# A change to a kernel

A Trainium2 kernel in raw Bass. Each change is traced through the code before it is run; then its result is given, and at the end why.

## The inputs

From the reference program:

~~~python
kernel_name = 'mk_vit_tower_d2_tok_img4096_r4_0674cf'
~~~

The reference program's inputs, by name, type and shape:

~~~text
x: float32 [16, 128, 64, 2]
L0_tok_log_dt: float32 [128]
L0_tok_B: float32 [128, 64, 2]
L0_tok_inv_A_real: float32 [128, 64]
L0_tok_A_imag: float32 [128, 64]
L0_attn_Wq: float32 [1024, 1024]
L0_attn_Wk: float32 [1024, 256]
L0_attn_Wv: float32 [1024, 256]
L0_attn_Wo: float32 [1024, 1024]
L0_ffn_route_w: float32 [8, 1024]
L0_ffn_A: float32 [8, 16, 1024]
L0_ffn_Bw: float32 [8, 1024, 16]
L1_ffn_W_base: float32 [1024, 1024]
L1_ffn_b_base: float32 [1024]
L1_ffn_enc0: float32 [32, 1024]
L1_ffn_enc1: float32 [8, 1024]
L1_ffn_coefs0: float32 [3, 1024, 32]
L1_ffn_coefs1: float32 [3, 1024, 8]
L1_ffn_mask0: bool [3, 1024, 32]
L1_ffn_mask1: bool [3, 1024, 8]
~~~

## The kernel

This version passes the check below. Parts that the changes do not touch are left out, as marked.

~~~python
import math
from contextlib import ExitStack
import numpy as np
import concourse.bass as bass
from concourse import mybir
DEBUG = None
FLAG_FROM = 0.0
F32 = mybir.dt.float32
BF16 = mybir.dt.bfloat16
F32R = mybir.dt.float32r
U32 = mybir.dt.uint32
U8 = mybir.dt.uint8
# ... lines 13 to 15 left out
P = 128
C, T, N = 16, 128, 64
L = 1024
KC = L // P
HEADS, KV, DH = 32, 8, 32
GRP = HEADS // KV
NQKV = L + 2 * KV * DH
# ... lines 23 to 28 left out
LB = 128
LA = L // LB
HC = 8
NCH = T // HC
def s4d_phase(nc, d, cst, s4d_out, qbuf, wload):
    ctx = ExitStack()
    with ctx:
        sb = lambda name, shape, dt=F32: ctx.enter_context(nc.sbuf_tensor(name, shape, dt))
        sem = lambda name: ctx.enter_context(nc.semaphore(name))
# ... lines 38 to 40 left out
        xT = sb("xT", [P, T, C])
# ... lines 42 to 63 left out
        ps = ctx.enter_context(nc.psum_tensor("ps", [P, 8, 512], F32))
# ... lines 65 to 71 left out
        with nc.Block() as block:
# ... lines 73 to 97 left out
            def _(dve):
# ... lines 99 to 168 left out
                def turns(i):
# ... lines 170 to 177 left out
                    V.tensor_tensor(chunk, chunk, rnd[:, :], ALU.subtract).then_inc(s_a1, 1)
# ... lines 179 to 183 left out
                def mix(i):
                    for par in range(2):
# ... lines 186 to 193 left out
                        V.tensor_tensor(Qd[:, par, :, :], Q[:, bass.ds(q_at(k), HC), :], Ed[:, par, :, :], ALU.mult).then_inc(s_qd, 1)
# ... lines 195 to 215 left out
            def _(pe):
                pe.wait_ge(d_cst, 16 * len(cst))
# ... lines 218 to 253 left out
            def _(act):
                A = nc.scalar.activation
                act.wait_ge(d_par, 64)
                A(dt[:, :], logdt[:, :], ACT.Exp)
                A(Ar[:, :], invA[:, :], ACT.Exp).then_inc(s_exp1, 1)
# ... lines 259 to 261 left out
                A(dec[:, :, :], dec[:, :, :], ACT.Exp).then_inc(s_exp2, 1)
# ... lines 263 to 265 left out
                A(ang[:, :, :, :], ang[:, :, :, :], ACT.Sin, scale=TWO_PI).then_inc(s_sin, 1)
                bank = [0]
                def ev(dst, nb):
                    act.wait_ge(s_tr, bank[0] + 1)
                    A(dst, ps[:, bank[0] % 8, 0:nb * P].rearrange("p (k t) -> p k t", t=P), ACT.Copy).then_inc(s_ev, 1)
# ... lines 271 to 278 left out
                with act.Fori(0, NCH) as i:
                    act.wait_ge(s_turn, i + 1)
                    chunk = Q[:, bass.ds(q_at(i), HC), :]
                    A(chunk, chunk, ACT.Sin, scale=TWO_PI).then_inc(s_qs, 1)
# ... lines 283 to 290 left out
                def stage(i):
                    for par in range(2):
                        if not (isinstance(i, int) and i == 0):
                            act.wait_ge(d_st[par], 16 * i)
                        for q in range(HC // 4):
                            act.wait_ge(s_mm, 4 * i + 2 * par + q + 1)
                            A(ST[:, par, q * 512:(q + 1) * 512], ps[:, par * 2 + q, :], ACT.Copy).then_inc(s_st, 1)
# ... lines 298 to 308 left out
def attention_phase(nc, d, cst, s4d_out, HO, wraw, d_w):
    ctx = ExitStack()
    with ctx:
        sb = lambda name, shape, dt=F32: ctx.enter_context(nc.sbuf_tensor(name, shape, dt))
        sem = lambda name: ctx.enter_context(nc.semaphore(name))
        ident, nhalf, eps = cst["ident"], cst["nhalf"], cst["eps"]
        h3 = HO[:, :].rearrange("p (c l) -> p c l", l=L)
# ... lines 316 to 319 left out
        whi = sb("whi", [P, KC, NQKV], F32R); wlo = sb("wlo", [P, KC, NQKV], F32R)
        xn = sb("xn", [P, L]); xhi = sb("xhi", [P, KC, T], F32R); xlo = sb("xlo", [P, KC, T], F32R)
# ... lines 322 to 327 left out
        ps = ctx.enter_context(nc.psum_tensor("ps1", [P, 8, 512], F32))
        B_R, B_Q, B_S, B_PT, B_PV = 0, 2, 4, 6, 7
        KVD = KV * DH
        FREE = C - KC * NQKV // L
        d_c = sem("d_c"); d_h = sem("d_h")
        s_ln = sem("s_ln"); s_mv = sem("s_mv"); s_rs = sem("s_rs"); s_xn = sem("s_xn"); s_zero = sem("s_zero")
        s_tr = sem("s_tr1"); s_rev = sem("s_rev"); s_qkv = sem("s_qkv"); s_rp = sem("s_rp"); s_qk = sem("s_qk"); s_vn = sem("s_vn"); s_v = sem("s_v")
        s_tx = sem("s_tx"); s_txe = sem("s_txe"); s_xlo = sem("s_xlo")
        s_whi = sem("s_whi"); s_wlo = [sem("s_wlo0"), sem("s_wlo1")]
        s_sc = sem("s_sc"); s_mx = sem("s_mx"); s_nmx = sem("s_nmx"); s_exp = sem("s_exp"); s_rc = sem("s_rc"); s_pn = sem("s_pn"); s_pt = sem("s_pt")
        s_pte = sem("s_pte"); s_pv = sem("s_pv"); s_pve = sem("s_pve")
        def wait(eng, s, i, per, extra):
            if late_enough(i, per, extra):
                eng.wait_ge(s, count(i, per, extra))
        with nc.Block() as block:
            @block.sync
            def _(sp):
                for t, name in ((mask, "mask"), (identb, "identb"), (cosr, "cosr"), (sinr, "sinr")):
                    sp.dma_start(t[:, :], d[name]).then_inc(d_c, 16)
                def load(c):
                    sp.dma_start(h3[:, bass.ds(c, 1), :].rearrange("p o (a b) -> p (o a) b", b=LB),
                                 s4d_out[bass.ds(c, 1), :, :, :].rearrange("o a t b -> t (o a) b")).then_inc(d_h, 16)
                load(0)
                with sp.Fori(1, FREE) as c:
                    sp.wait_ge(d_h, c * 16)
                    load(c)
                for j in range(2):
                    sp.wait_ge(s_wlo[j], 3)
                with sp.Fori(FREE, C) as c:
                    sp.wait_ge(d_h, c * 16)
                    load(c)
                sp.wait_ge(d_h, C * 16)
            def low_parts(eng, ops, j):
                for m in range(3):
                    k, n = slice(4 * j, 4 * j + 4), slice(m * 512, m * 512 + 512)
                    eng.wait_ge(s_whi, 2 * m + j + 1)
                    ops.tensor_tensor(wlo[:, k, n], wraw[:, k, n], whi[:, k, n].bitcast(F32), ALU.subtract).then_inc(s_wlo[j], 1)
# ... lines 365 to 384 left out
                def body(i, ahead):
                    rope(i, 0)
                    if ahead:
                        norm(i + 1)
                    rope(i, 1)
                    rope(i, 2)
# ... lines 391 to 397 left out
            def _(dve):
                V = nc.vector
                dve.wait_ge(d_c, 64)
                def stats(i):
                    dve.wait_ge(d_h, (i + 1) * 16)
                    V.bn_stats(st[:, 0, :], h3[:, bass.ds(i, 1), 0:512])
                    V.bn_stats(st[:, 1, :], h3[:, bass.ds(i, 1), 512:1024]).then_inc(s_ln, 1)
# ... lines 405 to 407 left out
                def normalise(i):
                    dve.wait_ge(s_rs, i * 2 + 2)
                    wait(dve, s_tx, i, 2, 0)
                    V.tensor_scalar(xn[:, :], h3[:, bass.ds(i, 1), :], mv[:, 0:1], rs[:, 0:1], ALU.subtract, ALU.mult).then_inc(s_xn, 1)
                def rope(i, m):
# ... lines 413 to 415 left out
                    src = ps[:, B_Q + m % 2, 0:w].rearrange("p (h e) -> p h e", e=DH)
# ... lines 417 to 422 left out
                    for half in range(2):
                        other = slice((1 - half) * 16, (1 - half) * 16 + 16)
                        own = slice(half * 16, half * 16 + 16)
# ... lines 426 to 428 left out
                def low_x(i):
                    wait(dve, s_qkv, i, 3, 0)
                    for half in range(2):
                        dve.wait_ge(s_txe, i * 2 + half + 1)
                        w = slice(4 * half, 4 * half + 4)
                        V.tensor_tensor(xlo[:, w, :].rearrange("p k t -> p (k t)"), ps[:, B_R + half, :],
                                        xhi[:, w, :].rearrange("p k t -> p (k t)").bitcast(F32), ALU.subtract).then_inc(s_xlo, 1)
# ... lines 436 to 439 left out
                def maxima(i, g):
                    dve.wait_ge(s_sc, i * NG + g + 1)
                    V.tensor_reduce(mx[:, g % 2, :], ps[:, B_S + g % 2, :].rearrange("p (h k) -> p h k", k=T), AX.X, ALU.max).then_inc(s_mx, 1)
# ... lines 443 to 451 left out
                def body(i, first, second, ahead):
                    for s in range(NG + 2):
                        if second and 1 <= s <= NG:
                            probabilities(i - 1, s - 1)
                        if second and s < NG:
                            maxima(i - 1, s)
                        if first and s == NG + 1:
                            rope(i, 2)
                        if first and s == 2:
                            rope(i, 0)
                        if ahead and s == 4:
                            stats(i + 1)
                        if ahead and s == 5:
                            normalise(i + 1)
                        if first and s == 6:
                            rope(i, 1)
                    if ahead:
                        low_x(i + 1)
                    if first:
                        values(i)
# ... lines 472 to 482 left out
            def _(pe):
                M = nc.tensor.matmul
# ... lines 485 to 506 left out
                def project(i, steps, split):
                    for step in steps:
# ... lines 509 to 517 left out
                        if split and k % 4 == 0:
                            pe.wait_ge(s_wlo[k // 4], m + 1)
# ... lines 520 to 525 left out
                def scores(i, g):
# ... lines 527 to 531 left out
                    M(out, qT[:, g // 4, g % 4, :], kT[:, g // 4, :, :].rearrange("p j t -> p (j t)"), start=False, stop=True).then_inc(s_sc, 1)
# ... lines 533 to 538 left out
                def values(i, g):
# ... lines 540 to 543 left out
                    M(ps[:, B_PV, :], Vt[:, (g // 4) * P:(g // 4 + 1) * P], pT[:, g % 2, :], start=True, stop=True).then_inc(s_pv, 1)
                STEPS = [0, 4, 8, 10, 12, 14, 16, 18, 20, 24, 24]
                def body(i, first, second, ahead):
                    for s in range(NG + 2):
                        if second and s >= 2:
                            probsT(i - 1, s - 2)
                        if second and s < NG and s > 0:
                            scores(i - 1, s)
                        if first:
                            project(i, range(STEPS[s], STEPS[s + 1]), not second)
                        if second and s == 0:
                            scores(i - 1, 0)
                        if first and s == NG + 1:
                            transpose_qk(i, 1, ahead)
                        if second and s >= 2:
                            values(i - 1, s - 2)
                        if first and s == NG:
                            transpose_qk(i, 0, ahead)
                    if ahead:
                        transpose_x(i + 1, False)
                    if first:
                        transpose_qk(i, 2, ahead)
                pe.wait_ge(d_c, 64)
# ... lines 567 to 569 left out
                with pe.Fori(2, C - 1) as i:
# ... lines 571 to 574 left out
            def _(act):
                A = nc.scalar.activation
                def evict_x(i):
                    wait(act, s_qkv, i, 3, 0)
                    for half in range(2):
                        act.wait_ge(s_tx, i * 2 + half + 1)
                        A(xhi[:, 4 * half:4 * half + 4, :].rearrange("p k t -> p (k t)"), ps[:, B_R + half, :], ACT.Copy).then_inc(s_txe, 1)
                def high_parts():
                    act.wait_ge(d_w, 48)
                    for m in range(3):
                        for j in range(2):
                            k, n = slice(4 * j, 4 * j + 4), slice(m * 512, m * 512 + 512)
                            A(whi[:, k, n], wraw[:, k, n], ACT.Copy).then_inc(s_whi, 1)
                def evict_qk(i, m):
                    act.wait_ge(s_tr, i * 3 + m + 1)
                    if m == 0:
                        wait(act, s_sc, i, NG, 0)
                        for jj in range(4):
                            rows = slice(32 * jj, 32 * jj + 32)
                            A(kT[rows, :, jj, :], ps[rows, B_R, 0:2 * T].rearrange("p (j t) -> p j t", t=T), ACT.Copy).then_inc(s_rev, 1)
                    else:
                        A(qT[:, m - 1, :, :].rearrange("p g t -> p (g t)"), ps[:, B_R + m % 2, :], ACT.Copy).then_inc(s_rev, 1)
                def exps(i, g):
                    act.wait_ge(s_nmx, i * NG + g + 1)
                    wait(act, s_pt, i, NG, g - 1)
                    for j in range(4):
                        last = A(pr[:, g % 2, j, :], ps[:, B_S + g % 2, j * T:(j + 1) * T], ACT.Exp, bias=mx[:, g % 2, j:j + 1], scale=SCALE,
                                 accum_out=rsum[:, g % 2, j:j + 1])
                    last.then_inc(s_exp, 1)
                def evict_pT(i, g):
                    act.wait_ge(s_pt, i * NG + g + 1)
                    wait(act, s_pv, i, NG, g - 1)
                    A(pT[:, g % 2, :], ps[:, B_PT, :], ACT.Copy).then_inc(s_pte, 1)
                def outputs(i, g):
                    act.wait_ge(s_pv, i * NG + g + 1)
                    for jj in range(4):
                        rows = slice(32 * jj, 32 * jj + 32)
                        last = A(h3[rows, bass.ds(i, 1), g * T:(g + 1) * T], ps[rows, B_PV, jj * T:(jj + 1) * T], ACT.Copy)
                    last.then_inc(s_pve, 1)
                def body(i, first, second, ahead):
                    for s in range(NG + 2):
                        if second and s >= 2:
                            evict_pT(i - 1, s - 2)
                        if first and s == NG + 1:
                            evict_qk(i, 0)
                        if second and s >= 3:
                            outputs(i - 1, s - 3)
                        if second and s < NG:
                            exps(i - 1, s)
                        if first and s == NG + 1:
                            evict_qk(i, 1)
                    if second:
                        outputs(i - 1, NG - 1)
                    if ahead:
                        evict_x(i + 1)
                    if first:
                        evict_qk(i, 2)
                act.wait_ge(s_zero, 1)
                high_parts()
                evict_x(0)
                body(0, True, False, True)
                body(1, True, True, True)
                with act.Fori(2, C - 1) as i:
# ... lines 638 to 644 stand in the diff
        sem = lambda name: ctx.enter_context(nc.semaphore(name))
        ident, eps, nhalf = cst["ident"], cst["eps"], cst["nhalf"]
        h3 = HO[:, :].rearrange("p (c l) -> p c l", l=L)
# ... lines 648 to 661 stand in the diff
        def wait(eng, s, i, per, extra):
            if late_enough(i, per, extra):
                eng.wait_ge(s, count(i, per, extra))
# ... lines 665 to 679 stand in the diff
                load(0)
                with sp.Fori(1, C) as c:
# ... lines 682 to 693 stand in the diff
                    pool.wait_ge(s_mv, i + 1)
                    nc.gpsimd.tensor_tensor(ve[:, :], mv[:, 1:2], eps[:, :], ALU.add).then_inc(s_rs, 1)
                    pool.wait_ge(s_rs, i * 2 + 1)
                    nc.gpsimd.tensor_tensor(rs[:, :], ve[:, :], nhalf[:, :], ALU.pow).then_inc(s_rs, 1)
                with pool.Fori(0, C - 1) as i:
                    body(i, True)
                body(C - 1, False)
# ... lines 701 to 706 stand in the diff
                    if half == 0:
                        dve.wait_ge(d_h, i * 16 + 16)
                    dve.wait_ge(s_wo, i * 2 + half + 1)
                    if half == 0:
                        dve.wait_ge(s_oc, i + 1)
                    V.tensor_tensor(h3[:, bass.ds(i, 1), w], ps[:, B_O + half, :], h0[:, w], ALU.add).then_inc(s_res, 1)
                def stats(i):
                    dve.wait_ge(s_res, i * 2 + 2)
                    V.tensor_copy(nop[:, 1:2], eps[:, :])
                    for half in range(2):
                        last = V.bn_stats(st[:, half, :], h3[:, bass.ds(i, 1), half * 512:half * 512 + 512])
# ... lines 718 to 721 left out
                def normalise(i):
                    dve.wait_ge(s_rs, i * 2 + 2)
                    wait(dve, s_tn, i, 2, 0)
                    V.tensor_scalar(xn[:, :], h3[:, bass.ds(i, 1), :], mv[:, 0:1], rs[:, 0:1], ALU.subtract, ALU.mult).then_inc(s_xn, 1)
# ... lines 726 to 733 left out
                    V.tensor_copy(atf[:, :], at[:, 0:1]).then_inc(s_top, 1)
                    dve.wait_ge(s_top, i * 4 + 3)
                    V.tensor_scalar(rw[:, :], iota8[:, :], atf[:, 0:1], top[:, 0:1], ALU.is_equal, ALU.mult).then_inc(s_top, 1)
                    dve.wait_ge(s_top, i * 4 + 4)
                    V.tensor_tensor(wh[:, :, :], ra[:, E:EA].rearrange("p (e r) -> p e r", r=R),
                                    rw[:, :].unsqueeze(2).to_broadcast([P, E, R]), ALU.mult).then_inc(s_wh, 1)
                def finish(i):
                    for half in range(2):
                        w = slice(half * 512, half * 512 + 512)
                        dve.wait_ge(s_up, i * 2 + half + 1)
                        o = h3[:, bass.ds(i, 1), w]
                        V.tensor_tensor(o, ps[:, B_UP + half, :], o, ALU.add).then_inc(s_out, 1)
                def body(i, first, second):
                    if second:
                        choose(i - 1)
                    if first:
                        residual(i, 0)
                        residual(i, 1)
                        stats(i)
                    if second:
                        finish(i - 1)
                    if first:
                        normalise(i)
                body(0, True, False)
                with dve.Fori(1, C) as i:
                    body(i, True, True)
                body(C, False, True)
            @block.tensor
            def _(pe):
                M = nc.tensor.matmul
                pe.wait_ge(d_c, 16 * (3 + KC))
                for k in range(KC):
                    nc.tensor.transpose(ps[:, k, 0:E], route[:, k * P:(k + 1) * P], ident[0:E, 0:E])
                    nc.tensor.transpose(ps[:, k, E:EA], down[:, k * P:(k + 1) * P], ident[:, :]).then_inc(s_str, 1)
                for k in range(KC):
                    pe.wait_ge(s_sev, k + 1)
                    nc.tensor.transpose(ps[:, k, 0:P], upr[:, k, :, :].rearrange("p e r -> p (e r)"), ident[:, :]).then_inc(s_str, 1)
                pe.wait_ge(s_sev, 2 * KC)
                def transposes(done, bank, src, half):
# ... lines 773 to 785 stand in the diff
                        pe.wait_ge(s_xn, i)
                        for half in range(2):
                            wait(pe, s_out, i, 2, half - 3)
                            transposes(s_tn, B_TN, xn, half)
                        pe.wait_ge(s_tne, i * 2)
                        wait(pe, s_rae, i, 1, -1)
                        for k in range(KC):
# ... lines 793 to 805 stand in the diff
                            M(ps[:, B_UP + half, :], whT[:, :], up[:, half * 512:half * 512 + 512], start=True, stop=True).then_inc(s_up, 1)
                body(0, True, False)
                body(1, True, True)
                with pe.Fori(2, C) as i:
                    body(i, True, True)
                body(C, False, True)
# ... lines 812 to 824 stand in the diff
                            act.wait_ge(s_tn, (i - 1) * 2 + half + 1)
                            A(xT[:, 4 * half:4 * half + 4, :].rearrange("p k t -> p (k t)"), ps[:, B_TN + half, :], ACT.Copy).then_inc(s_tne, 1)
                        act.wait_ge(s_ra, i)
                        wait(act, s_wh, i, 1, -1)
                        A(ra[:, :], ps[:, B_RA, 0:EA], ACT.Copy).then_inc(s_rae, 1)
# ... lines 830 to 839 stand in the diff
TOP = int(math.log(L))
NV = 4
def correlation_phase(nc, d, cst, HO, vals, idxs, means, rstds):
    ctx = ExitStack()
    with ctx:
        sb = lambda name, shape, dt=F32: ctx.enter_context(nc.sbuf_tensor(name, shape, dt))
        sem = lambda name: ctx.enter_context(nc.semaphore(name))
        ident, eps, nhalf = cst["ident"], cst["eps"], cst["nhalf"]
        h3 = HO[:, :].rearrange("p (c l) -> p c l", l=L)
        fwd = sb("fwd", [P, 4, 2, K2])
        signs = sb("signs", [1, K2]); nyq = sb("nyq", [P, 2, 1])
        invE = sb("invE", [P, 2, K2 + 1]); invX = sb("invX", [1, K2 + 1]); invO = sb("invO", [P, 2, K2])
        y = sb("y", [P, L]); ev = sb("ev", [P, K1 + 1]); od = sb("od", [P, K1 + 1]); fold = sb("fold", [P, 2, 4, K2])
        foldT = sb("foldT", [P, 8, TG * T])
        sqr = sb("sqr", [P, 2, TG * T]); sqi = sb("sqi", [P, 4, TG * T]); power = sb("power", [P, 4, TG * T])
# ... lines 855 to 857 left out
        ps = ctx.enter_context(nc.psum_tensor("ps4", [P, 8, 512], F32))
        B_T, B_F, B_E, B_O = 0, 2, 6, 7
        d_c = sem("d_c4")
        s_ln = sem("s_ln4"); s_mv = sem("s_mv4"); s_rs = sem("s_rs4"); s_y = sem("s_y4"); s_keep = sem("s_keep"); s_ev = sem("s_ev4")
        s_fe = sem("s_fe"); s_od = sem("s_od"); s_fo = sem("s_fo"); s_t = sem("s_t4"); s_te = sem("s_te4"); s_f = sem("s_f4"); s_sq = sem("s_sq")
        s_pw = sem("s_pw"); s_inv = sem("s_inv"); s_even = sem("s_even"); s_corr = sem("s_corr"); s_mid = sem("s_mid"); s_max = sem("s_max"); s_idx = sem("s_idx")
        s_kv = sem("s_kv")
        def wait(eng, s, i, per, extra):
            if late_enough(i, per, extra):
                eng.wait_ge(s, count(i, per, extra))
        back = lambda t, hi, n: t[:, hi:hi - n:-1]
        with nc.Block() as block:
            @block.sync
            def _(sp):
                for t, name in ((fwd, "fwd"), (signs, "signs"), (nyq, "nyq"), (invE, "invE"), (invX, "invX"), (invO, "invO")):
                    sp.dma_start(t[tuple([slice(None)] * len(t.shape))], d[name]).then_inc(d_c, 16)
            @block.gpsimd
            def _(pool):
                G = nc.gpsimd
                def norm(t):
# ... lines 878 to 882 left out
                    G.tensor_copy(rstds[:, bass.ds(t, 1)], rs[:, :])
                    G.tensor_copy(means[:, bass.ds(t, 1)], mv[:, 0:1]).then_inc(s_keep, 1)
                def odd(t, k):
                    pool.wait_ge(s_y, t + 1)
                    wait(pool, s_fo, t, 3, 0)
                    G.tensor_tensor(od[:, 1:K1], y[:, 1:K1], back(y, L - 1, K1 - 1), ALU.subtract).then_inc(s_od, 1)
                    pool.wait_ge(s_od, t + 1)
                    wait(pool, s_t, t, 2, -2)
                    G.tensor_tensor(fold[:, k % 2, 1, 1:K2], od[:, 1:K2], back(od, K1 - 1, K2 - 1), ALU.subtract).then_inc(s_fo, 1)
# ... lines 892 to 899 left out
                def keep(t, k):
                    pool.wait_ge(s_idx, t + 1)
                    G.tensor_copy(vals[:, bass.ds(t, 1), :], vt[:, k % 2, :])
                    G.tensor_copy(idxs[:, bass.ds(t, 1), :], it[:, k % 2, :]).then_inc(s_kv, 1)
                def body(g, first, second):
                    for k in range(TG):
                        if first:
                            norm(g * TG + k)
                            odd(g * TG + k, k)
                        if second and k >= 1:
                            keep((g - 1) * TG + k - 1, k - 1)
                    if second:
                        keep((g - 1) * TG + TG - 1, TG - 1)
                    if first:
                        powers(g)
                body(0, True, False)
                body(1, True, True)
                with pool.Fori(2, C // TG) as g:
# ... lines 918 to 920 left out
            def _(dve):
                V = nc.vector
                def fold_tile(t, k):
# ... lines 924 to 933 left out
                    V.tensor_scalar(y[:, :], h3[:, bass.ds(t, 1), :], mv[:, 0:1], rs[:, 0:1], ALU.subtract, ALU.mult).then_inc(s_y, 1)
# ... lines 935 to 956 left out
                def body(g, first, second):
                    for k in range(TG):
                        if first:
                            fold_tile(g * TG + k, k)
                        if second and k >= 1:
                            largest((g - 1) * TG + k - 1, k - 1)
                    if second:
                        largest((g - 1) * TG + TG - 1, TG - 1)
# ... lines 965 to 970 left out
            def _(pe):
                M = nc.tensor.matmul
# ... lines 973 to 981 left out
                def forward(g):
                    pe.wait_ge(s_te, (g + 1) * 2 * TG)
                    for j in range(4):
                        odd, mc = divmod(j, 2)
                        cols = slice(mc * P, (mc + 1) * P)
                        for part in range(2):
                            wait(pe, s_sq, g, 8, 2 * j + part - 3)
                            out = ps[:, B_F + 2 * (j % 2) + part, :]
                            src = 2 * odd + part
# ... lines 991 to 998 left out
                def inverse(t, k):
# ... lines 1000 to 1003 left out
                    M(ps[:, B_E, 0:K2 + 1], sqi[0:1, 0, rows], invX[0:1, :], start=False, stop=True).then_inc(s_inv, 1)
# ... lines 1005 to 1008 left out
                pe.wait_ge(d_c, 96)
                def body(g, first, second):
                    for k in range(TG):
                        if first:
                            transposes(g * TG + k, k)
                        if second:
                            if k == 0:
                                pe.wait_ge(s_pw, g * 4)
                            inverse((g - 1) * TG + k, k)
                    if first:
                        forward(g)
# ... lines 1020 to 1025 left out
            def _(act):
                A = nc.scalar.activation
                def body(g, first, second):
                    for k in range(TG):
                        if first:
                            t = g * TG + k
                            if k == 0:
                                wait(act, s_f, g, 8, 0)
                            for half in range(2):
                                act.wait_ge(s_t, t * 2 + half + 1)
                                A(foldT[:, 4 * half:4 * half + 4, k * T:(k + 1) * T], ps[:, B_T + half, :].rearrange("p (q t) -> p q t", t=T),
                                  ACT.Copy).then_inc(s_te, 1)
                        if second:
                            u = (g - 1) * TG + k
                            act.wait_ge(s_inv, u * 2 + 1)
                            wait(act, s_corr, u, 1, 0)
                            A(even[:, :], ps[:, B_E, 0:K2 + 1], ACT.Copy).then_inc(s_even, 1)
                    if first:
                        for j in range(4):
                            for part in range(2):
                                act.wait_ge(s_f, g * 8 + 2 * j + part + 1)
                                if part == 0:
                                    wait(act, s_pw, g, 4, j - 1)
                                elif j == 0:
                                    wait(act, s_inv, g, 2 * TG, 0)
                                dst = sqi[:, j, :] if part else sqr[:, j % 2, :]
                                A(dst, ps[:, B_F + 2 * (j % 2) + part, :], ACT.Square).then_inc(s_sq, 1)
# ... lines 1053 to 1057 left out
def shift_phase(nc, d, cst, HO, vals, idxs, means, rstds, scale, shift):
    ctx = ExitStack()
    with ctx:
        sb = lambda name, shape, dt=F32: ctx.enter_context(nc.sbuf_tensor(name, shape, dt))
        sem = lambda name: ctx.enter_context(nc.semaphore(name))
        ident = cst["ident"]
        h3 = HO[:, :].rearrange("p (c l) -> p c l", l=L)
# ... lines 1065 to 1070 left out
        ps = ctx.enter_context(nc.psum_tensor("ps5", [P, 512], F32))
        s = sem("s_chain5"); s_d = sem("s_diff"); s_e = sem("s_exp5"); s_f = sem("s_flag"); s_ft = sem("s_flagT"); s_r = sem("s_roll")
        with nc.Block() as block:
# ... lines 1074 to 1082 left out
            def _(dve):
# ... lines 1084 to 1091 left out
                V.tensor_tensor(ex[:, :, :], v, v[:, :, 0:1].to_broadcast([P, C, NV]), ALU.subtract).then_inc(s_d, 1)
# ... lines 1093 to 1128 left out
                with dve.If(general > 0):
# ... lines 1130 to 1145 left out
                    with dve.Fori(0, C) as t:
# ... lines 1147 to 1149 left out
                        V.tensor_scalar(y[:, :], tile, means[:, bass.ds(t, 1)], rstds[:, bass.ds(t, 1)], ALU.subtract, ALU.mult).then_inc(s_r, 1)
                        with dve.Fori(0, 2 * NV) as q:
# ... lines 1152 to 1164 left out
                            V.scalar_tensor_tensor(tile, ra[:, :], wv[:, bass.ds(t, 1), bass.ds(q, 1)], tile, ALU.mult, ALU.add).then_inc(s_r, 1)
                    V.memset(scale[:, :], 1.0)
                    V.memset(shift[:, :], 0.0)
def fourier_weights_phase(nc, d, cst, weff):
    ctx = ExitStack()
    with ctx:
        sb = lambda name, shape, dt=F32: ctx.enter_context(nc.sbuf_tensor(name, shape, dt))
        sem = lambda name: ctx.enter_context(nc.semaphore(name))
# ... lines 1173 to 1178 left out
        ps = ctx.enter_context(nc.psum_tensor("ps6", [P, 8, 512], F32))
        d_co = sem("d_co"); d_ba = [sem(f"d_ba{k}") for k in range(2)]; d_wb = [sem(f"d_wb{k}") for k in range(2)]; d_en = sem("d_en")
        s_c = sem("s_c6"); s_ws = sem("s_ws"); s_wf = sem("s_wf"); s_wfe = sem("s_wfe"); s_w = sem("s_w6"); s_we = sem("s_we6")
        s_ba = sem("s_ba")
        with nc.Block() as block:
            @block.sync
            def _(sp):
# ... lines 1186 to 1195 left out
                for k in range(2):
                    if k:
                        sp.wait_ge(s_w, KC)
                    sp.dma_start(wb[:, :, :], d["L1_ffn_W_base"][:, k * L // 2:(k + 1) * L // 2].rearrange("(k p) n -> p k n", p=P)).then_inc(d_wb[k], 16)
            @block.vector
            def _(dve):
                V = nc.vector
                dve.wait_ge(d_co, 64 * KC)
# ... lines 1204 to 1209 left out
            def _(pe):
                M = nc.tensor.matmul
# ... lines 1212 to 1237 left out
            def _(act):
                A = nc.scalar.activation
                act.wait_ge(s_wf, 1)
                A(wf[:, :].rearrange("p (h n) -> p h n", h=2), ps[0:RR, 0:2, :], ACT.Copy, scale=0.5).then_inc(s_wfe, 1)
                for n in range(2 * KC):
                    dc, half = divmod(n, 2)
                    act.wait_ge(s_w, n + 1)
                    A(weff[:, dc, half * 512:(half + 1) * 512], ps[:, 2 + n % 4, :], ACT.Copy).then_inc(s_we, 1)
def output_phase(nc, d, cst, HO, scale, shift, weff, out):
    ctx = ExitStack()
    with ctx:
        sb = lambda name, shape, dt=F32: ctx.enter_context(nc.sbuf_tensor(name, shape, dt))
        sem = lambda name: ctx.enter_context(nc.semaphore(name))
# ... lines 1251 to 1253 left out
        h3 = sb("h3", [P, 2, L]); xn = sb("xn7", [P, L]); xT = sb("xT7", [P, 2, KC, T]); hb = sb("hb", [P, 2, L]); o = sb("o7", [P, 2, L])
        st = sb("st7", [P, 2, 6]); mv = sb("mv7", [P, 2]); ve = sb("ve7", [P, 1]); rs = sb("rs7", [P, 1]); nop = sb("nop7", [P, 4])
        ps = ctx.enter_context(nc.psum_tensor("ps7", [P, 8, 512], F32))
        d_b = sem("d_b7"); d_out = [sem("d_out0"), sem("d_out1")]
        s_h = sem("s_h7"); s_ln = sem("s_ln7"); s_mv = sem("s_mv7"); s_rs = sem("s_rs7"); s_xn = sem("s_xn7"); s_hb = sem("s_hb7")
        s_t = sem("s_t7"); s_te = sem("s_te7"); s_mm = sem("s_mm7"); s_o = sem("s_o7")
        def wait(eng, s, i, per, extra):
            if late_enough(i, per, extra):
                eng.wait_ge(s, count(i, per, extra))
# ... lines 1263 to 1268 left out
        with nc.Block() as block:
            @block.sync
            def _(sp):
                sp.dma_start(bias[:, :], d["L1_ffn_b_base"].rearrange("(a n) -> a n", a=1).to_broadcast([P, L])).then_inc(d_b, 16)
                def store(i):
                    for p in range(2):
                        sp.wait_ge(s_o, i * 4 + 2 * p + 2)
                        sp.dma_start(out[bass.ds(i * 2 + p, 1), :, :].rearrange("o t l -> t (o l)"), o[:, p, :]).then_inc(d_out[p], 16)
# ... lines 1277 to 1281 left out
            def _(pool):
                G = nc.gpsimd
                pool.wait_ge(d_b, 16)
                def body(i):
                    for p in range(2):
                        pool.wait_ge(s_mv, i * 2 + p + 1)
                        G.tensor_tensor(ve[:, :], mv[:, 1:2], eps[:, :], ALU.add).then_inc(s_rs, 1)
                        pool.wait_ge(s_rs, i * 4 + 2 * p + 1)
                        G.tensor_tensor(rs[:, :], ve[:, :], nhalf[:, :], ALU.pow).then_inc(s_rs, 1)
                        wait(pool, s_o, i, 4, 2 * p - 2)
                        G.tensor_tensor(hb[:, p, :], h3[:, p, :], bias[:, :], ALU.add).then_inc(s_hb, 1)
                pairs(pool, body, NP - 1)
            @block.vector
            def _(dve):
                V = nc.vector
                def norm(i, p):
# ... lines 1298 to 1310 left out
                    V.tensor_scalar(xn[:, :], h3[:, p, :], mv[:, 0:1], rs[:, 0:1], ALU.subtract, ALU.mult).then_inc(s_xn, 1)
# ... lines 1312 to 1320 left out
                def body(i):
                    if isinstance(i, int) and i == 0:
                        norm(0, 0)
                        norm(0, 1)
                        return
                    if isinstance(i, int) and i == NP:
                        add(NP - 1, 0)
                        add(NP - 1, 1)
                        return
                    for p in range(2):
                        add(i - 1, p)
                        norm(i, p)
# ... lines 1333 to 1338 left out
            def _(pe):
                M = nc.tensor.matmul
# ... lines 1341 to 1348 left out
                def product(i, p):
                    pe.wait_ge(s_te, i * 4 + 2 * p + 2)
                    for half in range(2):
                        wait(pe, s_o, i, 4, 2 * p + half - 3)
                        for k in range(KC):
                            last = M(ps[:, 4 + 2 * p + half, :], xT[:, p, k, :], weff[:, k, half * 512:half * 512 + 512], start=(k == 0), stop=(k == KC - 1))
                        last.then_inc(s_mm, 1)
                transposes(0, 0)
                def body(i, more):
                    transposes(i, 1)
                    product(i, 0)
                    if more:
                        transposes(i + 1, 0)
                    product(i, 1)
                body(0, True)
                with pe.Fori(1, NP - 1) as i:
# ... lines 1365 to 1367 left out
            def _(act):
                def body(i):
                    for p in range(2):
                        wait(act, s_mm, i, 4, 2 * p - 2)
                        for half in range(2):
                            act.wait_ge(s_t, i * 4 + 2 * p + half + 1)
                            nc.scalar.activation(xT[:, p, 4 * half:4 * half + 4, :].rearrange("p k t -> p (k t)"), ps[:, 2 * p + half, :], ACT.Copy).then_inc(s_te, 1)
                pairs(act, body, NP - 1)
def constants():
# ... lines 1377 to 1381 left out
    pos = np.arange(T, dtype=np.float32)
# ... lines 1383 to 1393 left out
    c["mask"] = np.tile(np.where(np.tril(np.ones((T, T), bool)), 0.0, -1e30).astype(np.float32), (1, GRP)).astype(bf16)
# ... lines 1395 to 1423 left out
def build(nc, d, out, s4d_out):
    ctx = ExitStack()
    with ctx:
        sb = lambda name, shape, dt=F32: ctx.enter_context(nc.sbuf_tensor(name, shape, dt))
        cst = {"ident": sb("ident", [P, P]), "iota_b": sb("iota_b", [P, LB]), "quarter": sb("quarter", [P, 1]), "avec": sb("avec", [P, LA]),
               "eps": sb("eps", [P, 1]), "nhalf": sb("nhalf", [P, 1])}
        H = sb("H", [P, C * L])
        with nc.semaphore("d_w") as d_w:
            wraw = H[:, C * L - KC * NQKV:].rearrange("p (k n) -> p k n", n=NQKV)
            def wload(sp):
                at = 0
                for name in ("L0_attn_Wk", "L0_attn_Wv", "L0_attn_Wq"):
                    w = d[name].shape[1]
                    sp.dma_start(wraw[:, :, at:at + w], d[name].rearrange("(k p) n -> p k n", p=P)).then_inc(d_w, 16)
                    at += w
# ... lines 1439 to 1448 stand in the diff
        shift_phase(nc, d, cst, H, vals, idxs, means, rstds, scale, shift)
        weff = sb("weff", [P, KC, L])
        fourier_weights_phase(nc, d, cst, weff)
        output_phase(nc, d, cst, H, scale, shift, weff, out)
        if DEBUG in ("B1", "B2"):
            with nc.semaphore("dbg") as dbg, nc.Block() as block:
                @block.sync
                def _(sp):
                    sp.dma_start(out.rearrange("c t l -> t c l"), H[:, :].rearrange("p (c l) -> p c l", l=L)).then_inc(dbg, 16)
                    sp.wait_ge(dbg, 16)
            return
def kernel(**inputs):
# ... lines 1461 to 1469 left out
    kind = "ExternalOutput" if DEBUG == "A" else "Internal"
    s4d_out = nc.dram_tensor("s4d_out", [C, LA, T, LB], F32, kind=kind).ap()
    out = nc.dram_tensor("out", [C, T, L], F32, kind="ExternalOutput").ap()
    build(nc, aps, out, s4d_out)
    r = _run(nc, [arrays], core_ids=[0])
    return r.results[0]["out"]
~~~

## The check

Each version is built for the chip and then run in the instruction-level simulator with its race detector on. The run must end, and the outputs must be finite and agree with the reference within bounds. A version can fail by a data race, a semaphore race, a deadlock, NaN or inf, wrong values, a read of memory that it has not written, or a refusal by the build. The simulator fills memory that was never written with NaN and refuses most reads of bytes that still belong to an earlier tile.

## Change 1, to the kernel above

~~~diff
--- before.py
+++ after.py
@@ -638,7 +638,7 @@
                     body(i, True, True, True)
                 body(C - 1, True, True, False)
                 body(C, False, True, False)
-def lora_phase(nc, d, cst, s4d_out, HO, wo, adapt, up):
+def lora_phase(nc, d, cst, s4d_out, HO, adapt, up):
     ctx = ExitStack()
     with ctx:
         sb = lambda name, shape, dt=F32: ctx.enter_context(nc.sbuf_tensor(name, shape, dt))
@@ -648,14 +648,17 @@
         EA = E + E * R
         down = sb("down", [P, L]); route = sb("route", [E, L]); upr = sb("upr", [P, KC, E, R])
         iota8 = sb("iota8", [P, E])
-        h0 = sb("h0", [P, L]); oc = sb("oc", [P, L]); xn = sb("xn2", [P, L]); xT = sb("xT2", [P, KC, T])
+        h0 = sb("h0", [P, L])
+        wo = sb("wo", [P, KC, L]); whi = sb("wohi", [P, KC, L], F32R); wlo = sb("wolo", [P, KC, L], F32R)
+        ohi = sb("ohi", [P, L], F32R); olo = sb("olo", [P, L], F32R)
+        xn = sb("xn2", [P, L]); xT = sb("xT2", [P, KC, T])
         st = sb("st2", [P, 2, 6]); mv = sb("mv2", [P, 2]); ve = sb("ve3", [P, 1]); rs = sb("rs2", [P, 1]); nop = sb("nop2", [P, 4])
         ra = sb("ra", [P, EA]); top = sb("top", [P, 8]); at = sb("at", [P, 8], U32); atf = sb("atf", [P, 1])
         rw = sb("rw", [P, E]); wh = sb("wh", [P, E, R]); whT = sb("whT", [P, T])
         ps = ctx.enter_context(nc.psum_tensor("ps2", [P, 8, 512], F32))
         B_O, B_TN, B_UP, B_RA, B_WH = 2, 4, 4, 6, 7
         d_c = sem("d_c2"); d_wo = sem("d_wo"); d_h = sem("d_h2")
-        s_str = sem("s_str"); s_sev = sem("s_sev")
+        s_str = sem("s_str"); s_sev = sem("s_sev"); s_whi = sem("s_wohi"); s_wlo = [sem("s_wolo0"), sem("s_wolo1")]; s_ohi = sem("s_ohi")
         s_oc = sem("s_oc"); s_to = sem("s_to"); s_toe = sem("s_toe"); s_tn = sem("s_tn"); s_tne = sem("s_tne"); s_wo = sem("s_wo"); s_res = sem("s_res"); s_ln = sem("s_ln2"); s_mv = sem("s_mv2")
         s_rs = sem("s_rs2"); s_xn = sem("s_xn2"); s_ra = sem("s_ra"); s_rae = sem("s_rae"); s_top = sem("s_top"); s_wh = sem("s_wh")
         s_wht = sem("s_wht"); s_whe = sem("s_whe"); s_up = sem("s_up"); s_out = sem("s_out2")
@@ -665,15 +668,15 @@
         with nc.Block() as block:
             @block.sync
             def _(sp):
-                src = d["L0_attn_Wo"].rearrange("(jh jj gi e) n -> jj e jh gi n", jh=2, jj=4, gi=4)
-                for jj in range(4):
-                    for jh in range(2):
-                        sp.dma_start(wo[32 * jj:32 * jj + 32, 4 * jh:4 * jh + 4, :], src[jj, :, jh, :, :]).then_inc(d_wo, 16)
                 sp.dma_start(down[:, :], d["L0_ffn_A"].rearrange("e r n -> (e r) n")).then_inc(d_c, 16)
                 sp.dma_start(route[:, :], d["L0_ffn_route_w"]).then_inc(d_c, 16)
                 sp.dma_start(iota8[:, :], d["iota_b"][:, 0:E]).then_inc(d_c, 16)
                 for k in range(KC):
                     sp.dma_start(upr[:, k, :, :], d["L0_ffn_Bw"][:, k * P:(k + 1) * P, :].rearrange("e o r -> o e r")).then_inc(d_c, 16)
+                src = d["L0_attn_Wo"].rearrange("(jh jj gi e) n -> jj e jh gi n", jh=2, jj=4, gi=4)
+                for jh in range(2):
+                    for jj in range(4):
+                        sp.dma_start(wo[32 * jj:32 * jj + 32, 4 * jh:4 * jh + 4, :], src[jj, :, jh, :, :]).then_inc(d_wo, 16)
                 def load(c):
                     sp.dma_start(h0[:, :].rearrange("p (a b) -> p a b", b=LB),
                                  s4d_out[bass.ds(c, 1), :, :, :].rearrange("o a t b -> t (o a) b")).then_inc(d_h, 16)
@@ -682,12 +685,19 @@
                     sp.wait_ge(s_res, c * 2)
                     load(c)
                 sp.wait_ge(d_h, C * 16)
+            def low_parts(eng, ops, j):
+                for jh in range(2):
+                    k = slice(4 * jh + 2 * j, 4 * jh + 2 * j + 2)
+                    eng.wait_ge(s_whi, jh + 1)
+                    ops.tensor_tensor(wlo[:, k, :], wo[:, k, :], whi[:, k, :].bitcast(F32), ALU.subtract).then_inc(s_wlo[j], 1)
             @block.gpsimd
             def _(pool):
                 def own(i):
                     wait(pool, s_wo, i, 2, 0)
-                    nc.gpsimd.tensor_copy(oc[:, :], h3[:, bass.ds(i, 1), :]).then_inc(s_oc, 1)
+                    pool.wait_ge(s_ohi, i + 1)
+                    nc.gpsimd.tensor_tensor(olo[:, :], h3[:, bass.ds(i, 1), :], ohi[:, :].bitcast(F32), ALU.subtract).then_inc(s_oc, 1)
                 own(0)
+                low_parts(pool, nc.gpsimd, 1)
                 def body(i, ahead):
                     if ahead:
                         own(i + 1)
@@ -701,6 +711,7 @@
             @block.vector
             def _(dve):
                 V = nc.vector
+                low_parts(dve, V, 0)
                 dve.wait_ge(d_c, 16 * (3 + KC))
                 def residual(i, half):
                     w = slice(half * 512, half * 512 + 512)
@@ -773,13 +784,17 @@
                     for k in range(4):
                         last = nc.tensor.transpose(ps[:, bank + half, k * P:(k + 1) * P], src[:, (4 * half + k) * P:(4 * half + k + 1) * P], ident[:, :])
                     last.then_inc(done, 1)
-                def output(i, half):
+                def output(i, half, split):
                     wait(pe, s_res, i, 2, half - 1)
                     if half == 0:
                         pe.wait_ge(s_oc, i + 1)
-                        pe.wait_ge(d_wo, 16 * 8)
                     for k in range(KC):
-                        last = M(ps[:, B_O + half, :], oc[:, k * T:(k + 1) * T], wo[:, k, half * 512:half * 512 + 512], start=(k == 0), stop=(k == KC - 1))
+                        if split and half == 0 and k % 2 == 0:
+                            pe.wait_ge(s_wlo[k // 2 % 2], k // 4 + 1)
+                        out, n, o = ps[:, B_O + half, :], slice(half * 512, half * 512 + 512), slice(k * T, (k + 1) * T)
+                        M(out, ohi[:, o], whi[:, k, n], start=(k == 0), stop=False)
+                        M(out, ohi[:, o], wlo[:, k, n], start=False, stop=False)
+                        last = M(out, olo[:, o], whi[:, k, n], start=False, stop=(k == KC - 1))
                     last.then_inc(s_wo, 1)
                 def body(i, first, second):
                     if second:
@@ -793,13 +808,13 @@
                             last = M(ps[:, B_RA, 0:EA], xT[:, k, :], adapt[:, k, :], start=(k == 0), stop=(k == KC - 1))
                         last.then_inc(s_ra, 1)
                     if first:
-                        output(i, 0)
+                        output(i, 0, not second)
                     if second:
                         pe.wait_ge(s_wh, i)
                         wait(pe, s_whe, i, 1, -1)
                         nc.tensor.transpose(ps[:, B_WH, 0:P], wh[:, :, :].rearrange("p e r -> p (e r)"), ident[:, :]).then_inc(s_wht, 1)
                     if first:
-                        output(i, 1)
+                        output(i, 1, not second)
                     if second:
                         pe.wait_ge(s_whe, i)
                         for half in range(2):
@@ -812,13 +827,22 @@
             @block.scalar
             def _(act):
                 A = nc.scalar.activation
+                def own(i):
+                    wait(act, s_wo, i, 2, 0)
+                    A(ohi[:, :], h3[:, bass.ds(i, 1), :], ACT.Copy).then_inc(s_ohi, 1)
+                own(0)
                 for k in range(KC):
                     act.wait_ge(s_str, k + 1)
                     A(adapt[:, k, :], ps[:, k, 0:EA], ACT.Copy).then_inc(s_sev, 1)
                 for k in range(KC):
                     act.wait_ge(s_str, KC + k + 1)
                     A(up[:, k * P:(k + 1) * P], ps[:, k, 0:P], ACT.Copy).then_inc(s_sev, 1)
-                def body(i, first, second):
+                for jh in range(2):
+                    act.wait_ge(d_wo, 64 * (jh + 1))
+                    k = slice(4 * jh, 4 * jh + 4)
+                    A(whi[:, k, :], wo[:, k, :], ACT.Copy).then_inc(s_whi, 1)
+                own(1)
+                def body(i, first, second, ahead):
                     if second:
                         wait(act, s_ra, i, 1, -1)
                         for half in range(2):
@@ -830,10 +854,13 @@
                         act.wait_ge(s_wht, i)
                         wait(act, s_up, i, 2, -2)
                         A(whT[:, :], ps[:, B_WH, 0:P], ACT.Copy).then_inc(s_whe, 1)
-                body(1, True, True)
-                with act.Fori(2, C) as i:
-                    body(i, True, True)
-                body(C, False, True)
+                    if ahead:
+                        own(i + 1)
+                body(1, True, True, True)
+                with act.Fori(2, C - 1) as i:
+                    body(i, True, True, True)
+                body(C - 1, True, True, False)
+                body(C, False, True, False)
 K1, K2 = L // 2, L // 4
 NLAG = K1 + 1
 TG = 4
@@ -1439,10 +1466,9 @@
             s4d_phase(nc, d, cst, s4d_out, H, wload)
             attention_phase(nc, d, cst, s4d_out, H, wraw, d_w)
         with ExitStack() as wctx:
-            wo = wctx.enter_context(nc.sbuf_tensor("wo", [P, KC, L], F32))
             adapt = wctx.enter_context(nc.sbuf_tensor("adapt", [P, KC, E + E * R], F32))
             up = wctx.enter_context(nc.sbuf_tensor("up", [P, L], F32))
-            lora_phase(nc, d, cst, s4d_out, H, wo, adapt, up)
+            lora_phase(nc, d, cst, s4d_out, H, adapt, up)
         vals, idxs = sb("vals", [P, C, 8]), sb("idxs", [P, C, 8])
         means, rstds, scale, shift = (sb(name, [P, C]) for name in ("means", "rstds", "scale", "shift"))
         correlation_phase(nc, d, cst, H, vals, idxs, means, rstds)
~~~

### Trace

Step 1. The diff in order.
- `lora_phase` loses its `wo` argument. `wo` becomes a phase-local tensor, and `whi`, `wlo` ([P, KC, L], F32R) and `ohi`, `olo` ([P, L], F32R) replace `oc`.
- New semaphores: `s_whi`, `s_wlo[0..1]`, `s_ohi`.
- sync: the eight `wo` loads move behind the `d_c` loads, and the loop order becomes `jh` outer, `jj` inner; all still add 16 to `d_wo`.
- A `low_parts` helper is added; pool runs it with j=1, vector with j=0.
- pool `own` now subtracts `ohi` into `olo` instead of copying to `oc`.
- PE `output` runs three matmuls per k, waits on `s_wlo`, and drops `pe.wait_ge(d_wo, 16 * 8)`.
- scalar gains `own`, the `whi` copies with `d_wo` waits, and an `ahead` flag; its loop now ends at C-1 with two unrolled bodies behind it.
- `build` no longer allocates `wo`.

Step 2. Space. Taking E*R = 128 from `down`'s (e r) rows and an E of 8 from `top` and `iota8` widths, EA = 136. In bytes per partition: H 65536, the visible constants about 1100, `adapt` 4352, `up` 4096, `down`, `route` and `upr` 12288, `h0` 4096, `wo`+`whi`+`wlo` 98304, `ohi`+`olo` 8192, `xn`+`xT` 8192, `ra`+`wh`+`whT` 1568, small tiles about 300. The sum is about 208024. The Trainium skill's SBUF page gives 224 KiB less a 16 KiB descriptor carveout, which is about 208 KiB. About 4.9 KB remains, so it fits on these figures. E and some lines are left out, so the margin is not exact.

Step 3. Operand legality. `A(ohi[:, :], h3[:, bass.ds(i, 1), :], ACT.Copy)` reads and writes SBUF on scalar; the pool subtraction touches SBUF only. The F32R outputs and `.bitcast(F32)` inputs have the form of the `xhi`, `whi` and `wlo` instructions in the attention phase. Each matmul has a [128,128] stationary part and 512 fp32 columns, one bank. Nothing illegal shows.

Step 4. Is `ohi` overwritten while pool or PE still needs it? Scalar `own(i+1)` waits for `s_wo >= 2(i+1)`. PE reaches that count only after `pe.wait_ge(s_oc, i + 1)`, and `s_oc` comes from pool's read of `ohi`. So at i+1 = 1 the count 2 implies that pool's `own(0)` and both halves of output(0) are complete. The same wait covers `olo` on pool. Vector's write of h3 in `residual` waits on `s_oc`, hence on pool, hence on `s_ohi`; both h3 reads are ordered before it.

Step 5. Is there a cycle through `s_ohi`? First trips: scalar `own(0)` gives 1; pool's `own(0)` follows; the setup transposes need only `d_c` and scalar; `whi` follows them. PE output(0) takes `s_oc` 1 and the `s_wlo` counts and brings `s_wo` to 2. Scalar `own(1)` brings `s_ohi` to 2 and pool `own(1)` proceeds in its body(0), then makes `s_rs` 2 from vector's stats(0).
At i=1, scalar needs `s_tn` 1 and 2, `s_ra` 1 and `s_wht` 1. PE gives `s_wht` after output(1,0), which needs `s_oc` 2, already made. `own(2)` waits for `s_wo` 4, given by output(1,1) after `s_res` 2. Pool's `own(2)` then runs and makes the `s_rs` values that normalise(1) needs. Nothing in scalar's body(1) needs normalise(1). A middle trip i=8 repeats this with `own(9)` at `s_wo` 18.
Last: scalar calls own for 0, 1, then 2 to 15 from bodies 1 to 14; body(15) and body(16) pass False. Pool calls `own(0)` and `own(1..15)`. Both total 16, so the counts agree.

Step 6. Do the `s_wlo` waits match the pieces? `low_parts` j=0 writes k 0-1 then 4-5; j=1 writes 2-3 then 6-7. PE at k = 0, 2, 4, 6 waits `s_wlo[0]`>=1, `s_wlo[1]`>=1, `s_wlo[0]`>=2, `s_wlo[1]`>=2. Each wait covers its pair, and each `s_wlo` has one producing engine. `whi` is covered through `s_whi`, which scalar raises in its own order. The half 1 and later outputs come after these waits on PE.

Step 7. PSUM. output(0) writes bank 2 after `pe.wait_ge(s_sev, 2 * KC)`, so the setup evacuations are finished. The three products per k share one group: start on k=0's first, stop on k=7's last. Bank reuse keeps `wait(pe, s_res, i, 2, half - 1)`. Precision of hi*hi + hi*lo + lo*hi loses only the lo*lo term.

Step 8. Who guarantees that `wo` has landed before scalar reads it? The removed PE wait demanded 128, the full total. Its replacement is
`act.wait_ge(d_wo, 64 * (jh + 1))`, that is 64 for jh=0 and 128 for jh=1.
The loads are
`for jh in range(2): for jj in range(4): sp.dma_start(...).then_inc(d_wo, 16)`
with no wait between them. All eight are issued back to back, so all can be in flight on one semaphore. Does a value of 64 mean the four jh=0 loads have landed?

Step 9. The Trainium skill's page on DMA says that completion is not FIFO per issuing engine, that each participating engine posts its own +1, and that when two in-flight DMAs share a semaphore a wait can be met by the later one's increments. For example, engines that are ahead may already have posted their +1 for jh=1 loads while another engine is behind: the count is 64 while one 32-row block of `wo[:, 0:4, :]` is still arriving. Each block is a 32-partition destination.
Does an earlier wait close it? Scalar has waited on `s_str`, which follows from `d_c` increments of the loads issued before `wo`; those say nothing about `d_wo`. No sync wait stands between jh=0 and jh=1. Nothing closes it.

Step 10. Comparison with waits elsewhere. The h loads in attention have `sp.wait_ge(d_h, c * 16)` before each `load(c)`, and `d_ba`, `d_wb` are one semaphore per chunk; `d_w` and `d_c` are waited only at their full totals. The `d_wo` >= 64 wait is the one partial count on loads in flight. The second wait, 128, is sound.

Step 11. Weighing. Space, shapes, `s_ohi` counts, `s_wlo` mapping and bank reuse hold up. The certain fault, present on every schedule since all eight loads are issued unwaited, is the wait at 64 that increments of different DMAs can meet. The unordered read of `wo` by the first `whi` copy is its consequence. The forecast is a report of a semaphore race on `d_wo`.

Verdict before the run: it fails with a semaphore race (chance of passing: 7 in 100).

### Result

The version failed with a semaphore race.

~~~text
SemaphoreRace: Activation (I-3779) waits for semaphore $157 d_wo >= 64, which can be met by SP (I-3258) (incremented it to 16), SP (I-3259) (incremented it to 32), SP (I-3260) (incremented it to 48), SP (I-3261) (incremented it to 64) and also by SP (I-3262) (incremented it to 80), SP (I-3263) (incremented it to 96), SP (I-3264) (incremented it to 112), SP (I-3265) (incremented it to 128): on hardware the wait may pass after either.
~~~

## Trying a fix

Steps 8 and 9 found this fault: Activation (I-3779) is the `jh` = 0 wait for `d_wo` >= 64, SP I-3258 to I-3261 load that half, and I-3262 to I-3265 the other. Each half needs its own semaphore, which keeps the early start.

~~~diff
--- before.py
+++ after.py
@@ -658,5 +658,5 @@
         ps = ctx.enter_context(nc.psum_tensor("ps2", [P, 8, 512], F32))
         B_O, B_TN, B_UP, B_RA, B_WH = 2, 4, 4, 6, 7
-        d_c = sem("d_c2"); d_wo = sem("d_wo"); d_h = sem("d_h2")
+        d_c = sem("d_c2"); d_wo = [sem("d_wo0"), sem("d_wo1")]; d_h = sem("d_h2")
         s_str = sem("s_str"); s_sev = sem("s_sev"); s_whi = sem("s_wohi"); s_wlo = [sem("s_wolo0"), sem("s_wolo1")]; s_ohi = sem("s_ohi")
         s_oc = sem("s_oc"); s_to = sem("s_to"); s_toe = sem("s_toe"); s_tn = sem("s_tn"); s_tne = sem("s_tne"); s_wo = sem("s_wo"); s_res = sem("s_res"); s_ln = sem("s_ln2"); s_mv = sem("s_mv2")
@@ -677,5 +677,5 @@
                 for jh in range(2):
                     for jj in range(4):
-                        sp.dma_start(wo[32 * jj:32 * jj + 32, 4 * jh:4 * jh + 4, :], src[jj, :, jh, :, :]).then_inc(d_wo, 16)
+                        sp.dma_start(wo[32 * jj:32 * jj + 32, 4 * jh:4 * jh + 4, :], src[jj, :, jh, :, :]).then_inc(d_wo[jh], 16)
                 def load(c):
                     sp.dma_start(h0[:, :].rearrange("p (a b) -> p a b", b=LB),
@@ -839,5 +839,5 @@
                     A(up[:, k * P:(k + 1) * P], ps[:, k, 0:P], ACT.Copy).then_inc(s_sev, 1)
                 for jh in range(2):
-                    act.wait_ge(d_wo, 64 * (jh + 1))
+                    act.wait_ge(d_wo[jh], 64)
                     k = slice(4 * jh, 4 * jh + 4)
                     A(whi[:, k, :], wo[:, k, :], ACT.Copy).then_inc(s_whi, 1)
~~~

Each semaphore now receives exactly four increments of 16, so its wait for 64 is a full total and cannot be met by the other half's loads. Each `whi` copy reads only the half that its wait covers. One more semaphore is allocated, and no SBUF space. The remaining risk is a fault that the first report hid, in the F32R products or the `s_ohi` order, though the counts recounted there agree. Chance of passing: 88 in 100.

The patched version passed the check.

The run confirms that two semaphores, each waited on at its full total of 64, satisfy the check, and that the check finds no second fault behind the first; the patched version was not run on a chip. The patch cures the fault. It keeps the early start of the first `whi` copy and gives up nothing but one more semaphore. Separate semaphores are not the only cure: a `sp.wait_ge(d_wo, 64)` between the two groups of loads on the one old semaphore would order the later increments after the counted ones, but it would hold back the second group until the first had landed.

## Why change 1 failed

The rule that decides the case is on the Trainium skill's page about DMA: loads in flight may finish out of issue order, so a partial count on a shared semaphore does not say which ones landed. In the earlier kernel the same eight loads shared `d_wo`, but the printed reader waited for `16 * 8`, the full total.

The result on a chip could be wrong too: by the skill page, `whi` could be copied from bytes not yet landed. No run on a chip is shown.

The trace in hindsight. The cause was reached; steps 8 and 9 decided it and hold. The pass of the patched version bears them out.

Step 2's E of 8 is an inference from tile widths, and its sum recounts to 208024 bytes of about 208 KiB on that figure. Step 10's "the one partial count on loads in flight" covers printed lines only, since the transfers behind `d_par`, `d_co`, `d_ba` and `d_st` are left out. The runs settle that the build accepted the space and operands, and the pass settles that the `s_ohi` and `s_wlo` counts neither deadlock nor race in the simulator.

To carry over. When a wait for the full total of several loads in flight on one semaphore is split into partial totals, check that each part has its own semaphore, or that a wait separates the groups.
